# A change to a kernel

A Trainium2 kernel in raw Bass. Each change is traced through the code before it is run; then its result is given, and at the end why.

## The inputs

From the reference program:

~~~python
kernel_name = 'mk_decoder_preln_d2_seqx_r8_8f3ab1'
~~~

The reference program's inputs, by name, type and shape:

~~~text
x: float32 [32, 128, 128]
ctx_1024: float32 [32, 77, 128]
L0_attn_W_attn: float32 [128, 384]
L0_attn_b_attn: float32 [384]
L0_attn_W_proj: float32 [128, 128]
L0_attn_b_proj: float32 [128]
L0_xattn_ln1_w: float32 [128]
L0_xattn_ln1_b: float32 [128]
L0_xattn_ln2_w: float32 [128]
L0_xattn_ln2_b: float32 [128]
L0_xattn_Wq: float32 [128, 1024]
L0_xattn_Wkv: float32 [128, 2048]
L0_xattn_Wo: float32 [1024, 128]
L0_ffn_w_gate: float32 [384, 128]
L0_ffn_w_up: float32 [384, 128]
L0_ffn_w_down: float32 [128, 384]
L1_attn_w_qkv: float32 [384, 128]
L1_attn_w_out: float32 [128, 128]
L1_attn_b_out: float32 [128]
L1_xattn_Wq: float32 [128, 128]
L1_xattn_bq: float32 [128]
L1_xattn_Wkv: float32 [128, 256]
L1_xattn_bkv: float32 [256]
L1_xattn_Wproj: float32 [128, 128]
L1_xattn_bproj: float32 [128]
L1_ffn_gate_w: float32 [64, 128]
L1_ffn_gate_bias: float32 [64]
L1_ffn_eg_w: float32 [64, 64, 128]
L1_ffn_eu_w: float32 [64, 64, 128]
L1_ffn_ed_w: float32 [64, 128, 64]
L1_ffn_sg_w: float32 [128, 128]
L1_ffn_su_w: float32 [128, 128]
L1_ffn_sd_w: float32 [128, 128]
~~~

## The kernel

This version passes the check below. Parts that the changes do not touch are left out, as marked.

~~~python
from contextlib import ExitStack
import concourse.bass as bass
import numpy as np
from concourse import mybir
F32 = mybir.dt.float32
BF16 = mybir.dt.bfloat16
F32R = mybir.dt.float32r
ALU = mybir.AluOpType
ACT = mybir.ActivationFunctionType
AX = mybir.AxisListType
B, T, C, L = 32, 128, 128, 77
H, D = 16, 8
HC, NC = 4, 4
XH, XD = 16, 64
XC = XH // 2
VSTEP = 128 + D
EPS = 1e-5
MASKED = -1e30
class Names:
    pass
def wait(engine, semaphore, value):
    if not isinstance(value, int) or value > 0:
        engine.wait_ge(semaphore, value)
def exists(b):
    return not isinstance(b, int) or 0 <= b < B
def over_sequences(engine, body):
    body(0, 0)
    body(1, 1)
    with engine.Fori(1, B // 2 - 1) as i:
        body(2 * i, 0)
        body(2 * i + 1, 1)
    body(B - 2, 0)
    body(B - 1, 1)
def tok(t, b):
    if isinstance(b, int):
        return t[:, b * 128:(b + 1) * 128]
    return t[:, bass.ds(b * 128, 128)]
def one(t, b, p=128):
    if isinstance(b, int):
        return t[0:p, b:b + 1]
    return t[0:p, bass.ds(b, 1)]
class Attention:
    def __init__(self, keys, cross, first_value, split_weights, mask, wq, wk, wv, wo, bq, bk, bv, base):
        self.keys, self.cross, self.first_value, self.split_weights = keys, cross, first_value, split_weights
        self.mask, self.wq, self.wk, self.wv, self.wo = mask, wq, wk, wv, wo
        self.bq, self.bk, self.bv, self.base = bq, bk, bv, base
class AttentionSemaphores:
    def __init__(self, sem, stage):
# ... lines 49 to 52 left out
        self.projected = sem(f"{stage}_projected")
        self.keys = sem(f"{stage}_keys")
        self.values = sem(f"{stage}_values")
        self.scores = sem(f"{stage}_scores")
        self.maxed = sem(f"{stage}_maxed")
        self.exped = sem(f"{stage}_exped")
        self.probs_t = sem(f"{stage}_probs_t")
        self.probs_s = sem(f"{stage}_probs_s")
        self.weighted = sem(f"{stage}_weighted")
        self.recips = sem(f"{stage}_recips")
        self.recips_t = sem(f"{stage}_recips_t")
        self.recips_s = sem(f"{stage}_recips_s")
        self.heads_out = sem(f"{stage}_heads_out")
        self.projected_out = sem(f"{stage}_projected_out")
        self.updated = sem(f"{stage}_updated")
        self.own = sem(f"{stage}_own")
        self.measured = sem(f"{stage}_measured")
def attention_tensor(pe, nc, m, s, a):
    nk = a.keys
    def transpose_inputs(b, u):
        pe.wait_ge(s.normed, b + 1)
        wait(pe, s.keys, NC * b)
        last = nc.tensor.transpose(m.front[:, 0:128], m.xn[:, u, :], m.ident[:])
        if a.cross:
            pe.wait_ge(s.copied[u], 16 + 8 * (b - u))
            last = nc.tensor.transpose(m.front[:, 128:256], m.cs[:, u, :], m.ident[:])
        last.then_inc(s.transposed, 1)
    def project(b, u):
        pe.wait_ge(s.inputs_t, b + 1)
        x_t = m.xt[:, u, 0:128]
        kv_t = m.xt[:, u, 128:256] if a.cross else x_t
        nc.tensor.matmul(m.front[:, 128:256], a.wq, x_t, start=True, stop=True)
        nc.tensor.matmul(m.front[:, 256:384], a.wk, kv_t, start=True, stop=True)
        last = nc.tensor.matmul(m.front[:, 384:512], kv_t, a.wv, start=True, stop=True)
        if a.first_value:
            last = nc.tensor.matmul(m.front[:, 0:1], a.wv, m.xt[:, u, 0:1], start=True, stop=True)
        last.then_inc(s.projected, 1)
    def scores(b, u, c):
        j = NC * b + c
        pe.wait_ge(s.keys, j + 1)
        wait(pe, s.exped, j - 1)
        bank = m.score[c % 2][:, 0:HC * nk]
        if a.mask is not None:
            nc.tensor.matmul(bank, m.ident_b[:], a.mask(c), start=True, stop=False)
        kx = m.kx[:, u, HC * c:HC * c + HC, 0:nk]
        nc.tensor.matmul(bank, m.q[:, u, :], kx, start=a.mask is None, stop=True).then_inc(s.scores, 1)
    def transpose_probs(b, u, c):
        j = NC * b + c
        pe.wait_ge(s.exped, j + 1)
        wait(pe, s.probs_s, j - 1)
        for h in range(HC):
            last = nc.tensor.transpose(m.flip[c % 2][:, h * 128:h * 128 + 128], m.p[:, c % 2, h, :],
                                       m.ident[:])
        last.then_inc(s.probs_t, 1)
    def weigh(b, u, c):
        j = NC * b + c
        if c == 0:
            pe.wait_ge(s.values, b + 1)
            wait(pe, s.updated, b - 1)
        pe.wait_ge(s.probs_s, j + 1)
        for h in range(HC):
            g = HC * c + h
            last = nc.tensor.matmul(m.out[u][:, 0:128], m.vx[:, u, g * 128:g * 128 + 128],
                                    m.pt[:, c % 2, h, :], start=g == 0, stop=g == H - 1)
        last.then_inc(s.weighted, 1)
    def transpose_recips(b, u):
        pe.wait_ge(s.recips, b + 1)
        nc.tensor.transpose(m.out[u][:, 128:256], m.rx[:], m.ident[:]).then_inc(s.recips_t, 1)
    def project_out(b, u):
        pe.wait_ge(s.heads_out, b + 1)
        nc.tensor.matmul(m.out[u][:, 256:384], m.ot[:, u, :], a.wo, start=True, stop=True)\
            .then_inc(s.projected_out, 1)
    def body(b, u):
        for c in range(NC):
            transpose_probs(b, u, c)
            if c == 0 and exists(b + 1):
                transpose_inputs(b + 1, 1 - u)
            if c < 2:
                scores(b, u, c + 2)
            elif exists(b + 1):
                scores(b + 1, 1 - u, c - 2)
            if c == 0 and exists(b + 1):
                project(b + 1, 1 - u)
            if c == 0 and exists(b - 1):
                transpose_recips(b - 1, 1 - u)
            weigh(b, u, c)
            if c == 1 and exists(b - 1):
                project_out(b - 1, 1 - u)
    pe.wait_ge(m.s.weights, m.weights_in)
    transpose_inputs(0, 0)
    project(0, 0)
    scores(0, 0, 0)
    scores(0, 0, 1)
    over_sequences(pe, body)
    transpose_recips(B - 1, 1)
    project_out(B - 1, 1)
def attention_scalar(act, nc, m, s, a):
    def copy_inputs(b, u):
        act.wait_ge(s.transposed, b + 1)
        w = 256 if a.cross else 128
        nc.scalar.copy(m.xt[:, u, 0:w], m.front[:, 0:w]).then_inc(s.inputs_t, 1)
    def exponentials(b, u, c):
        j = NC * b + c
        act.wait_ge(s.maxed, j + 1)
        wait(act, s.probs_t, j - 1)
        for h in range(HC):
            last = nc.scalar.activation(m.p[:, c % 2, h, 0:a.keys],
                                        m.score[c % 2][:, h * a.keys:(h + 1) * a.keys], ACT.Exp,
                                        bias=m.nmax[:, c % 2, h:h + 1],
                                        accum_out=m.sums[:, u, HC * c + h:HC * c + h + 1])
        last.then_inc(s.exped, 1)
    def copy_probs(b, u, c):
        j = NC * b + c
        act.wait_ge(s.probs_t, j + 1)
        wait(act, s.weighted, j - 1)
        nc.scalar.copy(m.pt[:, c % 2, :, :].rearrange("p h t -> p (h t)"), m.flip[c % 2][:])\
            .then_inc(s.probs_s, 1)
    def copy_recips(b, u):
        act.wait_ge(s.recips_t, b + 1)
        nc.scalar.copy(m.rs[:, u, :], m.out[u][:, 128:256]).then_inc(s.recips_s, 1)
    def body(b, u):
        for c in range(NC):
            if c == 0 and exists(b + 1):
                copy_inputs(b + 1, 1 - u)
            copy_probs(b, u, c)
            if c < NC - 1:
                exponentials(b, u, c + 1)
            elif exists(b + 1):
                exponentials(b + 1, 1 - u, 0)
            if c == 0 and exists(b - 1):
                copy_recips(b - 1, 1 - u)
    copy_inputs(0, 0)
    exponentials(0, 0, 0)
    over_sequences(act, body)
    copy_recips(B - 1, 1)
def attention_vector(dve, nc, m, s, a):
    def normalise(b, u):
        wait(dve, s.transposed, b - 1)
        nc.vector.tensor_scalar(m.xn[:, u, :], tok(m.x, b), one(m.rstd, b), one(m.shift, b),
                                ALU.mult, ALU.add).then_inc(s.normed, 1)
    def queries(b, u):
        dve.wait_ge(s.projected, b + 1)
        nc.vector.tensor_scalar(m.q[:, u, :], m.front[:, 128:256], a.bq, float(D) ** -0.5,
                                ALU.add, ALU.mult)
    def keys(b, u, c):
        rows = slice(32 * c, 32 * c + 32)
        k = m.front[rows, 256:256 + a.keys].unsqueeze(1).broadcast_to([32, HC, a.keys])
        own = m.own_rows[rows, :].unsqueeze(2).broadcast_to([32, HC, a.keys])
        nc.vector.scalar_tensor_tensor(m.kx[rows, u, HC * c:HC * c + HC, 0:a.keys], k, a.bk[rows, :],
                                       own, ALU.add, ALU.mult).then_inc(s.keys, 1)
    def values(b, u):
        wide = m.vx[:, u, :].rearrange("p (h e) -> p h e", e=VSTEP)[:, :, 0:D]
        nc.vector.tensor_copy(wide, m.front[:, 384:512].rearrange("p (h d) -> p h d", d=D))\
            .then_inc(s.values, 1)
    def first_value(b, u):
        if a.first_value:
            wait(dve, s.heads_out, b - 1)
            nc.vector.tensor_copy(m.v0[:, u:u + 1], m.front[:, 0:1])
    def maxima(b, u, c):
        j = NC * b + c
        dve.wait_ge(s.scores, j + 1)
        nc.vector.tensor_reduce(m.nmax[:, c % 2, :],
                                m.score[c % 2][:, 0:HC * a.keys].rearrange("p (h k) -> p h k", h=HC),
                                AX.X, ALU.max, negate=True).then_inc(s.maxed, 1)
    def reciprocals(b, u):
        dve.wait_ge(s.exped, NC * b + NC)
        wait(dve, s.recips_t, b)
        nc.vector.reciprocal(m.rx[:].rearrange("p (h d) -> p h d", d=D),
                             m.sums[:, u, :].unsqueeze(2).broadcast_to([128, H, D]))\
            .then_inc(s.recips, 1)
    def heads_out(b, u):
        dve.wait_ge(s.recips_s, b + 1)
        dve.wait_ge(s.weighted, NC * b + NC)
        nc.vector.tensor_tensor(m.ot1[:], m.out[u][:, 0:128], m.rs[:, u, :], ALU.mult)\
            .then_inc(s.own, 1)
        dve.wait_ge(s.own, b + 1)
        extra = m.v0[:, u:u + 1] if a.first_value else a.bv
        nc.vector.tensor_scalar(m.ot[:, u, :], m.ot1[:], extra, None, ALU.add).then_inc(s.heads_out, 1)
    def update(b, u):
        dve.wait_ge(s.projected_out, b + 1)
        dve.wait_ge(s.based, b + 1)
        nc.vector.tensor_tensor(tok(m.x, b), m.out[u][:, 256:384], tok(m.x, b), ALU.add)\
            .then_inc(s.updated, 1)
    def statistics(b):
        dve.wait_ge(s.updated, b + 1)
        nc.vector.bn_stats(m.stats[:, b, :] if isinstance(b, int) else
                           m.stats[:, bass.ds(b, 1), :].rearrange("p a k -> p (a k)"), tok(m.x, b))\
            .then_inc(s.measured, 1)
    def body(b, u):
        for c in range(NC):
            if c < 2:
                maxima(b, u, c + 2)
            elif exists(b + 1):
                maxima(b + 1, 1 - u, c - 2)
            if c == 0 and exists(b - 1):
                reciprocals(b - 1, 1 - u)
            if c == 0 and exists(b + 1):
                queries(b + 1, 1 - u)
                keys(b + 1, 1 - u, 0)
                values(b + 1, 1 - u)
            if c == 1 and exists(b - 1):
                heads_out(b - 1, 1 - u)
            if c == 1 and exists(b + 1):
                first_value(b + 1, 1 - u)
            if c < 3 and exists(b + 1):
                keys(b + 1, 1 - u, c + 1)
            if c == 2 and exists(b - 1):
                update(b - 1, 1 - u)
            if c == 3 and exists(b - 1):
                statistics(b - 1)
            if c == 3 and exists(b + 2):
                normalise(b + 2, u)
    normalise(0, 0)
    normalise(1, 1)
    queries(0, 0)
    first_value(0, 0)
    for c in range(NC):
        keys(0, 0, c)
    values(0, 0)
    maxima(0, 0, 0)
    maxima(0, 0, 1)
    over_sequences(dve, body)
    reciprocals(B - 1, 1)
    heads_out(B - 1, 1)
    update(B - 1, 1)
    statistics(B - 1)
    dve.wait_ge(s.measured, B)
def attention_pool(pool, nc, m, s, a):
    def body(b, u):
        pool.wait_ge(s.normed, b + 1)
        nc.gpsimd.tensor_tensor(tok(m.x, b), tok(m.x, b), a.base, ALU.add).then_inc(s.based, 1)
        if a.split_weights:
            split_experts(pool, nc, m, m.es, b, u)
    over_sequences(pool, body)
def split_experts(pool, nc, m, s, k, u):
    at = slice(k * 128, k * 128 + 128) if isinstance(k, int) else bass.ds(k * 128, 128)
    pool.wait_ge(s.raw[u], 16 + 8 * (k - u))
    nc.gpsimd.tensor_copy(m.w_hi[:, :, at], m.raw[:, u, 0:3, :]).then_inc(s.split_hi, 1)
    if not (isinstance(k, int) and k == B):
        nc.gpsimd.tensor_copy(m.pick[:, at], m.raw[:, u, 3, :])
    pool.wait_ge(s.split_hi, k + 1)
    nc.gpsimd.tensor_tensor(m.w_lo[:, :, at], m.raw[:, u, 0:3, :], m.w_hi[:, :, at].bitcast(F32),
                            ALU.subtract).then_inc(s.split, 1)
class WideSemaphores:
    def __init__(self, sem, stage):
# ... lines 298 to 313 left out
        self.probs_s = sem(f"{stage}_probs_s")
        self.weighted = sem(f"{stage}_weighted")
        self.heads_s = sem(f"{stage}_heads_s")
        self.projected_out = sem(f"{stage}_projected_out")
        self.updated = sem(f"{stage}_updated")
        self.scaled = sem(f"{stage}_scaled")
        self.summed = sem(f"{stage}_summed")
        self.measured = sem(f"{stage}_measured")
KW = T + L
def wide_tensor(pe, nc, m, s):
    def weight_products(left, right, banks, made, saved):
        for g in range(4):
            wait(pe, saved, g - 1)
            for k in range(4):
                h = 4 * g + k
                last = nc.tensor.matmul(banks[g % 2][:, 128 * k:128 * k + 128], left[:, h, :],
                                        right[:, h, :], start=True, stop=True)
            last.then_inc(made, 1)
    def transpose_inputs(b, u):
        pe.wait_ge(s.latents, b + 1)
        pe.wait_ge(s.contexts, b + 1)
        wait(pe, s.inputs_t, b)
        nc.tensor.transpose(m.front[:, 0:128], m.kv[:, u, 0, :], m.ident[:])
        nc.tensor.transpose(m.front[:, 128:256], m.kv[:, u, 1, :], m.ident[:]).then_inc(s.transposed, 1)
    def ask(b, u, c):
        j = XC * b + c
        if c == 0:
            pe.wait_ge(s.inputs_t, b + 1)
        wait(pe, s.queries, j)
        for k in range(2):
            last = nc.tensor.matmul(m.ask[:, 128 * k:128 * k + 128], m.score_w[:, 2 * c + k, :],
                                    m.kvt[:, u, 0:T], start=True, stop=True)
        last.then_inc(s.asked, 1)
    def scores(b, u, c):
        j = XC * b + c
        pe.wait_ge(s.queries, j + 1)
        wait(pe, s.exped, j - 1)
        for k in range(2):
            last = nc.tensor.matmul(m.score[c % 2][:, KW * k:KW * k + KW],
                                    m.qs[:, c % 2, 128 * k:128 * k + 128], m.kvt[:, u, 0:KW],
                                    start=True, stop=True)
        last.then_inc(s.scores, 1)
    def transpose_probs(b, u, c):
        j = XC * b + c
        pe.wait_ge(s.probs, j + 1)
        wait(pe, s.probs_s, j)
        for part in range(2):
            for k in range(2):
                at = 256 * part + 128 * k
                last = nc.tensor.transpose(m.flip[0][:, at:at + 128],
                                           m.pw[:, c % 2, k, 128 * part:128 * part + 128], m.ident[:])
        last.then_inc(s.probs_t, 1)
    def weigh(b, u, c):
        j = XC * b + c
        pe.wait_ge(s.probs_s, j + 1)
        wait(pe, s.heads_s, j)
        for part in range(2):
            last = nc.tensor.matmul(m.mix[:, 0:256], m.kv[:, u, part, :],
                                    m.pwt[:, c % 2, 256 * part:256 * part + 256],
                                    start=part == 0, stop=part == 1)
        last.then_inc(s.weighted, 1)
    def project_out(b, u, c):
        j = XC * b + c
        if c == 0:
            wait(pe, s.updated, b - 1)
        pe.wait_ge(s.heads_s, j + 1)
        for k in range(2):
            last = nc.tensor.matmul(m.out[u][:, 0:128], m.us[:, c % 2, 128 * k:128 * k + 128],
                                    m.out_w[:, 2 * c + k, :], start=c == 0 and k == 0,
                                    stop=c == XC - 1 and k == 1)
        last.then_inc(s.projected_out, 1)
    def body(b, u):
        for c in range(XC):
            transpose_probs(b, u, c)
            if c < XC - 2:
                scores(b, u, c + 2)
            elif exists(b + 1):
                scores(b + 1, 1 - u, c + 2 - XC)
            weigh(b, u, c)
            if c == 1 and exists(b + 1):
                transpose_inputs(b + 1, 1 - u)
            if c < XC - 3:
                ask(b, u, c + 3)
            elif exists(b + 1):
                ask(b + 1, 1 - u, c + 3 - XC)
            if c > 0:
                project_out(b, u, c - 1)
            elif exists(b - 1):
                project_out(b - 1, 1 - u, XC - 1)
    pe.wait_ge(m.s.wide_in, m.wide_loads)
    weight_products(m.wq_t, m.wk_t, m.score, s.score_weights, s.score_saved)
    weight_products(m.wv_t, m.wo_r, m.flip, s.out_weights, s.out_saved)
    transpose_inputs(0, 0)
    pe.wait_ge(s.score_saved, 4)
    pe.wait_ge(s.out_saved, 4)
    ask(0, 0, 0)
    ask(0, 0, 1)
    scores(0, 0, 0)
    ask(0, 0, 2)
    scores(0, 0, 1)
    over_sequences(pe, body)
    project_out(B - 1, 1, XC - 1)
def wide_scalar(act, nc, m, s):
    def copy_inputs(b, u):
        act.wait_ge(s.transposed, b + 1)
        nc.scalar.copy(m.kvt[:, u, :], m.front[:, 0:256]).then_inc(s.inputs_t, 1)
    def copy_queries(b, u, c):
        j = XC * b + c
        act.wait_ge(s.asked, j + 1)
        wait(act, s.scores, j - 1)
        nc.scalar.copy(m.qs[:, c % 2, :], m.ask[:, 0:256]).then_inc(s.queries, 1)
    def exponentials(b, u, c):
        j = XC * b + c
        act.wait_ge(s.maxed, j + 1)
        wait(act, s.probs, j - 1)
        for k in range(2):
            last = nc.scalar.activation(m.ew[:, c % 2, k, :], m.score[c % 2][:, KW * k:KW * k + KW],
                                        ACT.Exp, bias=m.nmax[:, c % 2, k:k + 1],
                                        accum_out=m.sums[:, c % 2, k:k + 1])
        last.then_inc(s.exped, 1)
    def copy_probs(b, u, c):
        j = XC * b + c
        act.wait_ge(s.probs_t, j + 1)
        wait(act, s.weighted, j - 1)
        nc.scalar.copy(m.pwt[:, c % 2, :], m.flip[0][:]).then_inc(s.probs_s, 1)
    def body(b, u):
        for c in range(XC):
            copy_probs(b, u, c)
            if c < XC - 1:
                exponentials(b, u, c + 1)
            elif exists(b + 1):
                exponentials(b + 1, 1 - u, 0)
            if c == 1 and exists(b + 1):
                copy_inputs(b + 1, 1 - u)
            if c < XC - 3:
                copy_queries(b, u, c + 3)
            elif exists(b + 1):
                copy_queries(b + 1, 1 - u, c + 3 - XC)
    for g in range(4):
        act.wait_ge(s.score_weights, g + 1)
        nc.scalar.mul(m.score_w[:, 4 * g:4 * g + 4, :].rearrange("p h c -> p (h c)"), m.score[g % 2][:],
                      float(XD) ** -0.5).then_inc(s.score_saved, 1)
    for g in range(4):
        act.wait_ge(s.out_weights, g + 1)
        nc.scalar.copy(m.out_w[:, 4 * g:4 * g + 4, :].rearrange("p h c -> p (h c)"), m.flip[g % 2][:])\
            .then_inc(s.out_saved, 1)
    copy_inputs(0, 0)
    copy_queries(0, 0, 0)
    copy_queries(0, 0, 1)
    copy_queries(0, 0, 2)
    exponentials(0, 0, 0)
    over_sequences(act, body)
def wide_vector(dve, nc, m, s):
    def normalise(b, u):
        wait(dve, s.latents, b - 1)
        wait(dve, s.contexts, b - 1)
        nc.vector.tensor_scalar(m.xn[:, u, :], tok(m.x, b), one(m.rstd, b), one(m.shift, b),
                                ALU.mult, ALU.add)
        nc.vector.tensor_scalar(m.cs[0:L, u, :], tok(m.ctx, b)[0:L], one(m.crstd, b, L),
                                one(m.cshift, b, L), ALU.mult, ALU.add).then_inc(s.normed, 1)
    def maxima(b, u, c):
        j = XC * b + c
        dve.wait_ge(s.scores, j + 1)
        nc.vector.tensor_reduce(m.nmax[:, c % 2, 0:2],
                                m.score[c % 2][:, 0:2 * KW].rearrange("p (h k) -> p h k", h=2),
                                AX.X, ALU.max, negate=True).then_inc(s.maxed, 1)
    def probabilities(b, u, c):
        j = XC * b + c
        dve.wait_ge(s.exped, j + 1)
        nc.vector.reciprocal(m.rw[:, c % 2, :], m.sums[:, c % 2, 0:2]).then_inc(s.summed, 1)
        dve.wait_ge(s.summed, j + 1)
        wait(dve, s.probs_t, j - 1)
        for k in range(2):
            last = nc.vector.tensor_scalar(m.pw[:, c % 2, k, 0:KW], m.ew[:, c % 2, k, :],
                                           m.rw[:, c % 2, k:k + 1], None, ALU.mult)
        last.then_inc(s.probs, 1)
    def copy_heads(b, u, c):
        j = XC * b + c
        dve.wait_ge(s.weighted, j + 1)
        wait(dve, s.projected_out, j - 1)
        nc.vector.tensor_copy(m.us[:, c % 2, :], m.mix[:, 0:256]).then_inc(s.heads_s, 1)
    def update(b, u):
        dve.wait_ge(s.projected_out, XC * (b + 1))
        nc.vector.tensor_tensor(tok(m.x, b), m.out[u][:, 0:128], tok(m.x, b), ALU.add)\
            .then_inc(s.updated, 1)
    def statistics(b):
        dve.wait_ge(s.updated, b + 1)
        nc.vector.bn_stats(m.stats[:, b, :] if isinstance(b, int) else
                           m.stats[:, bass.ds(b, 1), :].rearrange("p a k -> p (a k)"), tok(m.x, b))\
            .then_inc(s.measured, 1)
    def body(b, u):
        for c in range(XC):
            if c < XC - 1:
                probabilities(b, u, c + 1)
            elif exists(b + 1):
                probabilities(b + 1, 1 - u, 0)
            if c < XC - 2:
                maxima(b, u, c + 2)
            elif exists(b + 1):
                maxima(b + 1, 1 - u, c + 2 - XC)
            copy_heads(b, u, c)
            if c == 1 and exists(b - 1):
                update(b - 1, 1 - u)
            if c == 2 and exists(b + 2):
                normalise(b + 2, u)
            if c == 3 and exists(b - 1):
                statistics(b - 1)
    normalise(0, 0)
    normalise(1, 1)
    maxima(0, 0, 0)
    maxima(0, 0, 1)
    probabilities(0, 0, 0)
    over_sequences(dve, body)
    update(B - 1, 1)
    statistics(B - 1)
    dve.wait_ge(s.measured, B)
def wide_pool(pool, nc, m, s):
    def body(b, u):
        pool.wait_ge(s.normed, b + 1)
        wait(pool, s.weighted, XC * (b - 1))
        nc.gpsimd.tensor_tensor(m.xa[:], m.xn[:, u, :], m.affine[:, 0, :], ALU.mult).then_inc(s.scaled, 1)
        nc.gpsimd.tensor_tensor(m.ca[0:L], m.cs[0:L, u, :], m.affine[0:L, 2, :], ALU.mult)\
            .then_inc(s.scaled, 1)
        pool.wait_ge(s.scaled, 2 * b + 2)
        nc.gpsimd.tensor_tensor(m.kv[:, u, 0, :], m.xa[:], m.affine[:, 1, :], ALU.add).then_inc(s.latents, 1)
        nc.gpsimd.tensor_tensor(m.kv[0:L, u, 1, :], m.ca[0:L], m.affine[0:L, 3, :], ALU.add)\
            .then_inc(s.contexts, 1)
        pool.wait_ge(s.latents, b + 1)
        pool.wait_ge(s.contexts, b + 1)
    over_sequences(pool, body)
FI, FT = 384, 3
GB = 4
G = B // GB
QW = 1024
QMAX, WQMAX, QBLOCK = 32767.0, 7.0, 32
MAGIC = 1.5 * 2.0 ** 23
class FeedForwardSemaphores:
    def __init__(self, sem, stage):
# ... lines 552 to 568 left out
        self.hidden_out = sem(f"{stage}_hidden_out")
        self.updated = sem(f"{stage}_updated")
(SX, IX, SU, FU, SG, FG, S2, F2, SO, FO) = range(10)
def quantised_weights(nc, m, link, w, sc, n_blocks):
# ... lines 573 to 584 left out
def ffn_vector(dve, nc, m, s, link):
    col = lambda k: m.scal[:, k:k + 1]
    def global_max(parts, n):
        nc.vector.tensor_reduce(m.lmax[:, n:n + 1], parts, AX.X, ALU.max).then_inc(s.local_max, 1)
        dve.wait_ge(s.all_max, n + 1)
        return m.gmax[:, n:n + 1]
    def scale_of(maximum, factors, k):
        link(nc.vector.tensor_scalar(m.tmp[:, 0:1], maximum, factors, None, ALU.mult))
        link(nc.vector.tensor_scalar(col(k), m.tmp[:, 0:1], 1.0 / QMAX, 1e-12, ALU.mult, ALU.max))
        link(nc.vector.reciprocal(m.tmp[:, 1:2], col(k)))
        link(nc.vector.tensor_scalar(col(k + 1), m.tmp[:, 1:2], factors, None, ALU.mult))
# ... lines 596 to 605 left out
    def round_inputs(g):
        wait(dve, s.transposed, g)
        cols = (m.xq[:, g * 512:(g + 1) * 512] if isinstance(g, int) else m.xq[:, bass.ds(g * 512, 512)])
        nc.vector.tensor_scalar(m.rq[:], cols, col(IX), MAGIC, ALU.mult, ALU.add).then_inc(s.step, 1)
        dve.wait_ge(s.step, g + 1)
        nc.vector.tensor_scalar(m.rq2[:], m.rq[:], MAGIC, None, ALU.subtract).then_inc(s.rounded, 1)
    def group_max(g):
        dve.wait_ge(s.copied, 2 * FT * (g + 1))
        for t, src in ((0, m.up), (1, m.gate)):
            view = src[:].rearrange("p (n k) -> p n k", n=FT)
            cols = view[:, :, g * 512:(g + 1) * 512] if isinstance(g, int) else view[:, :, bass.ds(g * 512, 512)]
            at = t * 32 + 3 * g
            dst = m.amax[:, at:at + FT] if isinstance(g, int) else m.amax[:, bass.ds(at, FT)]
            last = nc.vector.tensor_reduce(dst, cols, AX.X, ALU.max, apply_absolute_value=True)
        last.then_inc(s.reduced, 1)
# ... lines 621 to 630 left out
    def block(t, i):
        view = t[:].rearrange("p (n k) -> p n k", n=FT)
        return view[:, :, bass.ds(i * QW, QW)]
# ... lines 634 to 669 left out
    def round_hidden(i):
        gate = block(m.gate, i)
        nc.vector.tensor_scalar(gate, gate, col(FO), MAGIC, ALU.mult, ALU.add).then_inc(s.gates, 1)
        dve.wait_ge(s.gates, 7 * steps + i + 1)
        nc.vector.tensor_scalar(m.hq[:].rearrange("p (n k) -> p n k", n=FT), gate, MAGIC, None,
                                ALU.subtract).then_inc(s.hidden, 1)
    with dve.Fori(0, steps) as i:
        round_hidden(i)
        for q in range(QW // 128):
            dve.wait_ge(s.hidden_out, (QW // 128) * i + q + 1)
            x = tok(m.x, (QW // 128) * i + q)
            nc.vector.scalar_tensor_tensor(x, m.bank[q % 4][:, 0:128], col(SO), x, ALU.mult, ALU.add)\
                .then_inc(s.updated, 1)
    dve.wait_ge(s.updated, B)
    with dve.Fori(0, B) as b:
        nc.vector.bn_stats(m.stats[:, bass.ds(b, 1), :].rearrange("p a k -> p (a k)"),
# ... lines 686 to 705 left out
def ffn_tensor(pe, nc, m, s):
# ... lines 707 to 715 left out
    def group(g):
        pe.wait_ge(s.rounded, g + 1)
        wait(pe, s.rounded_t, g)
        for q in range(GB):
            last = nc.tensor.transpose(m.bank[6][:, q * 128:q * 128 + 128], m.rq2[:, q * 128:q * 128 + 128],
                                       m.ident[:])
        last.then_inc(s.transposed, 1)
        pe.wait_ge(s.rounded_t, g + 1)
        for t in range(2 * FT):
            wait(pe, s.copied, 2 * FT * (g - 1) + t + 1)
            nc.tensor.matmul(m.bank[t][:], m.wug_t[:, t * 128:t * 128 + 128], m.rqt[:],
                             start=True, stop=True).then_inc(s.projected, 1)
# ... lines 728 to 733 left out
    def step(i):
        pe.wait_ge(s.hidden, i + 1)
        for q in range(per):
            wait(pe, s.updated, per * i + q - 3)
            for t in range(FT):
                last = nc.tensor.matmul(m.bank[q % 4][:, 0:128], hq[:, t, q * 128:q * 128 + 128],
                                        m.wdn_t[:, t * 128:t * 128 + 128], start=t == 0, stop=t == FT - 1)
            last.then_inc(s.hidden_out, 1)
# ... lines 742 to 744 left out
def ffn_pool(pool, nc, m, s):
    for n in range(5):
        pool.wait_ge(s.local_max, n + 1)
        nc.gpsimd.partition_all_reduce(m.gmax[:, n:n + 1], m.lmax[:, n:n + 1], 128,
                                       bass.bass_isa.ReduceOp.max).then_inc(s.all_max, 1)
E, EK, EG, EGK = 64, 6, 8, 4
NT = E // 2 + 1
LAG = 3
class ExpertSemaphores:
    def __init__(self, sem, stage):
# ... lines 755 to 774 left out
        self.out_t = sem(f"{stage}_out_t")
        self.updated = sem(f"{stage}_updated")
def moe_tensor(pe, nc, m, s):
    def transpose_inputs(g):
        pe.wait_ge(s.normed, g + 1)
        for q in range(GB):
            last = nc.tensor.transpose(m.misc[:, q * 128:q * 128 + 128], m.xg[:, q, :], m.ident[:])
        last.then_inc(s.x_t, 1)
    def logits(g):
        pe.wait_ge(s.x_f, g + 1)
        for q in range(GB):
            last = nc.tensor.matmul(m.misc[:, q * E:q * E + E], m.xf[:, q * 128:q * 128 + 128],
                                    m.gate_w[:], start=True, stop=True)
        last.then_inc(s.logits, 1)
    def transpose_shares(g):
        pe.wait_ge(s.routed, g + 1)
        for q in range(GB):
            last = nc.tensor.transpose(m.misc[:, q * 128:q * 128 + 128], m.share[:, q, :].bitcast(F32),
                                       m.ident[:])
        last.then_inc(s.shares_t, 1)
    def three(bank, w_hi, w_lo, x_hi, x_lo, first=True, last=True):
        nc.tensor.matmul(bank, w_hi, x_hi, start=first, stop=False)
        nc.tensor.matmul(bank, w_hi, x_lo, start=False, stop=False)
        return nc.tensor.matmul(bank, w_lo, x_hi, start=False, stop=last)
    def project(g, u, k):
        n, tile = NT * g + k, slice(128 * k, 128 * k + 128)
        if k == 0:
            pe.wait_ge(s.x_hi, g + 1)
            pe.wait_ge(s.x_lo, g + 1)
            pe.wait_ge(s.shares, g + 1)
        wait(pe, s.silus, n - 1)
        x_hi, x_lo = m.x_hi[:, u, :], m.x_lo[:, u, :]
        three(m.gate_bank[(k + u) % 2][:], m.w_hi[:, 0, tile], m.w_lo[:, 0, tile], x_hi, x_lo)\
            .then_inc(s.gated, 1)
        wait(pe, s.products, n - 1)
        three(m.up_bank[(k + u) % 2][:], m.w_hi[:, 1, tile], m.w_lo[:, 1, tile], x_hi, x_lo)\
            .then_inc(s.upped, 1)
        if k < NT - 1:
            wait(pe, s.hiddens, n - 1)
            nc.tensor.matmul(m.share_bank[(k + u) % 2][:], m.pick[:, tile], m.share_t[:, u, :],
                             start=True, stop=True).then_inc(s.shared_out, 1)
    def project_down(g, k):
        n, tile = NT * g + k, slice(128 * k, 128 * k + 128)
        if k == 0:
            wait(pe, s.out_s, g)
        pe.wait_ge(s.los, n + 1)
        three(m.out_bank[:], m.w_hi[:, 2, tile], m.w_lo[:, 2, tile], m.h_hi[:, k % 3, :], m.h_lo[:, k % 3, :],
              first=k == 0, last=k == NT - 1).then_inc(s.downed, 1)
    def transpose_output(g):
        pe.wait_ge(s.out_s, g + 1)
        for q in range(GB):
            last = nc.tensor.transpose(m.misc[:, q * 128:q * 128 + 128], m.ys[:, q * 128:q * 128 + 128],
                                       m.ident[:])
        last.then_inc(s.out_t, 1)
    def body(g, u):
        before, after = group_exists(g - 1), group_exists(g + 1)
        for k in range(NT):
            project(g, u, k)
            if k >= LAG:
                project_down(g, k - LAG)
            elif before:
                project_down(g - 1, k - LAG + NT)
            if k == 4 and before:
                transpose_output(g - 1)
            if k == 7 and after:
                wait(pe, s.updated, GB * g)
                transpose_inputs(g + 1)
            if k == 9 and after:
                logits(g + 1)
            if k == 29 and after:
                transpose_shares(g + 1)
# ... lines 846 to 852 left out
def group_exists(g):
    return not isinstance(g, int) or 0 <= g < G
def over_groups(engine, body):
    body(0, 0)
    body(1, 1)
    with engine.Fori(1, G // 2 - 1) as i:
        body(2 * i, 0)
        body(2 * i + 1, 1)
    body(G - 2, 0)
    body(G - 1, 1)
def moe_scalar(act, nc, m, s):
    def copy_inputs(g):
        act.wait_ge(s.x_t, g + 1)
        wait(act, s.x_lo, g)
        nc.scalar.copy(m.xf[:], m.misc[:]).then_inc(s.x_f, 1)
    def routing_scores(g):
        act.wait_ge(s.logits, g + 1)
        nc.scalar.activation(m.sg[:], m.misc[:, 0:GB * E], ACT.Sigmoid).then_inc(s.scores, 1)
    def copy_shares(g, u):
        act.wait_ge(s.shares_t, g + 1)
        nc.scalar.copy(m.share_t[:, u, :], m.misc[:]).then_inc(s.shares, 1)
    def silu(g, u, k):
        n = NT * g + k
        act.wait_ge(s.gated, n + 1)
        wait(act, s.products, n - 1)
        nc.scalar.activation(m.sl[:, (k + u) % 2, :], m.gate_bank[(k + u) % 2][:], ACT.Silu)\
            .then_inc(s.silus, 1)
    def high_part(g, u, k):
        n = NT * g + k
        act.wait_ge(s.hiddens, n + 1)
        wait(act, s.downed, n - 2)
        nc.scalar.copy(m.h_hi[:, k % 3, :], m.h[:, (k + u) % 2, :]).then_inc(s.his, 1)
    def copy_output(g):
        act.wait_ge(s.downed, NT * (g + 1))
        nc.scalar.copy(m.ys[:], m.out_bank[:]).then_inc(s.out_s, 1)
    def body(g, u):
        before, after = group_exists(g - 1), group_exists(g + 1)
        for k in range(NT):
            silu(g, u, k)
            if k > 0:
                high_part(g, u, k - 1)
            elif before:
                high_part(g - 1, 1 - u, NT - 1)
            if k == 2 and before:
                copy_output(g - 1)
            if k == 7 and after:
                copy_inputs(g + 1)
            if k == 9 and after:
                routing_scores(g + 1)
            if k == 29 and after:
                copy_shares(g + 1, 1 - u)
    copy_inputs(0)
    routing_scores(0)
    copy_shares(0, 0)
# ... lines 907 to 909 left out
ROUTE_STEPS = 16
def moe_vector(dve, nc, m, s):
    def normalise(g):
        wait(dve, s.x_t, g)
        for q in range(GB):
            b = GB * g + q
            last = nc.vector.tensor_scalar(m.xg[:, q, :], tok(m.x, b), one(m.rstd, b), one(m.shift, b),
                                           ALU.mult, ALU.add)
        last.then_inc(s.normed, 1)
    def split_inputs(g, u):
        dve.wait_ge(s.x_f, g + 1)
        nc.vector.tensor_copy(m.x_hi[:, u, :], m.xf[:]).then_inc(s.x_hi, 1)
    rows = lambda t, n: t[:].rearrange("p (q n) -> p q n", n=n)
    def wide(t, n):
        return t.unsqueeze(2).broadcast_to([128, GB, n])
    def route(g, n):
        at = ROUTE_STEPS * g + n
        wait(dve, m.s.route, at)
        if n == 0:
            dve.wait_ge(s.scores, g + 1)
            last = nc.vector.tensor_tensor(rows(m.sc, E), rows(m.sg, E),
                                           m.gate_b[:].unsqueeze(1).broadcast_to([128, GB, E]), ALU.add)
        elif n == 1:
            last = nc.vector.tensor_reduce(m.gs[:], m.sc[:].rearrange("p (n k) -> p n k", k=E // EG),
                                           AX.X, ALU.max)
        elif n == 2:
            nc.vector.memset(m.tmp[:, 7:8], 0.0)
            for q in range(GB):
                last = nc.vector.max(m.g8[:, q, :], m.gs[:, q * EG:q * EG + EG])
        elif n == 3:
            least = m.g8[:, :, EGK - 1:EGK].broadcast_to([128, GB, EG])
            nc.vector.tensor_tensor(rows(m.ga, EG), rows(m.gs, EG), least, ALU.is_gt)
            last = nc.vector.tensor_tensor(rows(m.ge, EG), rows(m.gs, EG), least, ALU.is_equal)
        elif n == 4:
            nc.vector.tensor_reduce(m.na[:], rows(m.ga, EG), AX.X, ALU.add)
            last = nc.vector.tensor_tensor_scan(m.gp[:], m.fresh_g[:], m.ge[:], 0.0, ALU.mult, ALU.add)
        elif n == 5:
            last = nc.vector.tensor_tensor(rows(m.gq, EG), rows(m.gp, EG), wide(m.na[:], EG), ALU.add)
        elif n == 6:
            last = nc.vector.scalar_tensor_tensor(m.gp[:], m.gq[:], float(EGK), m.ge[:], ALU.is_le,
                                                  ALU.mult)
        elif n == 7:
            last = nc.vector.tensor_tensor(m.gq[:], m.gp[:], m.ga[:], ALU.add)
        elif n == 8:
# ... lines 954 to 981 left out
    def split_shares(g):
        dve.wait_ge(m.s.route, ROUTE_STEPS * (g + 1))
        wait(dve, s.shares_t, g)
        nc.vector.tensor_copy(m.share[:, :, 0:E], rows(m.w, E)).then_inc(m.s.halves, 1)
        dve.wait_ge(m.s.halves, g + 1)
        nc.vector.tensor_tensor(m.share[:, :, E:2 * E], rows(m.w, E), m.share[:, :, 0:E].bitcast(F32),
                                ALU.subtract).then_inc(s.routed, 1)
    def product(g, u, k):
        n = NT * g + k
        dve.wait_ge(s.upped, n + 1)
        dve.wait_ge(s.silus, n + 1)
        nc.vector.tensor_tensor(m.h1[:, (k + u) % 2, :], m.up_bank[(k + u) % 2][:],
                                m.sl[:, (k + u) % 2, :], ALU.mult).then_inc(s.products, 1)
    def hidden(g, u, k):
        n = NT * g + k
        dve.wait_ge(s.products, n + 1)
        wait(dve, s.los, n - 1)
        here = (k + u) % 2
        if k < NT - 1:
            dve.wait_ge(s.shared_out, (NT - 1) * g + k + 1)
            nc.vector.tensor_tensor(m.h[:, here, :], m.share_bank[here][:], m.h1[:, here, :], ALU.mult)\
                .then_inc(s.hiddens, 1)
        else:
            nc.vector.tensor_copy(m.h[:, here, :], m.h1[:, here, :]).then_inc(s.hiddens, 1)
    def update(g):
        dve.wait_ge(s.out_t, g + 1)
        for q in range(GB):
            x = tok(m.x, GB * g + q)
            nc.vector.tensor_tensor(x, m.misc[:, q * 128:q * 128 + 128], x, ALU.add)\
                .then_inc(s.updated, 1)
    def body(g, u):
        before, after = group_exists(g - 1), group_exists(g + 1)
        for k in range(NT):
            product(g, u, k)
            if k > 0:
                hidden(g, u, k - 1)
            elif before:
                hidden(g - 1, 1 - u, NT - 1)
            if k == 2 and after:
                normalise(g + 1)
            if k == 5 and before:
                update(g - 1)
            if k == 8 and after:
                split_inputs(g + 1, 1 - u)
            if 11 <= k < 11 + ROUTE_STEPS and after:
                route(g + 1, k - 11)
            if k == 27 and after:
                split_shares(g + 1)
# ... lines 1030 to 1038 left out
    def split_inputs(g, u):
        pool.wait_ge(s.x_hi, g + 1)
        wait(pool, s.logits, g + 1)
        nc.gpsimd.tensor_tensor(m.x_lo[:, u, :], m.xf[:], m.x_hi[:, u, :].bitcast(F32), ALU.subtract)\
            .then_inc(s.x_lo, 1)
    def low_part(g, u, k):
        n = NT * g + k
        pool.wait_ge(s.his, n + 1)
        nc.gpsimd.tensor_tensor(m.h_lo[:, k % 3, :], m.h[:, (k + u) % 2, :],
                                m.h_hi[:, k % 3, :].bitcast(F32), ALU.subtract).then_inc(s.los, 1)
    def body(g, u):
        for k in range(NT):
            if k > 0:
                low_part(g, u, k - 1)
            elif group_exists(g - 1):
                low_part(g - 1, 1 - u, NT - 1)
            if k == 10 and group_exists(g + 1):
                split_inputs(g + 1, 1 - u)
# ... lines 1057 to 1060 left out
    def __init__(self, dve, semaphore):
        self.dve, self.semaphore, self.count = dve, semaphore, 0
    def __call__(self, instruction):
        self.count += 1
        instruction.then_inc(self.semaphore, 1)
        self.dve.wait_ge(self.semaphore, self.count)
def inverse_root(nc, m, s, link, n, value, out, p):
    dve = link.dve
    dve.wait_ge(s.rooted, n)
    link(nc.vector.reciprocal(m.r0[0:p], m.root[0:p]))
    link(nc.vector.tensor_tensor(m.t0[0:p], m.r0[0:p], m.r0[0:p], ALU.mult))
    link(nc.vector.tensor_tensor(m.t0[0:p], m.t0[0:p], value, ALU.mult))
    link(nc.vector.tensor_scalar(m.t0[0:p], m.t0[0:p], -0.5, 1.5, ALU.mult, ALU.add))
    link(nc.vector.tensor_tensor(out, m.r0[0:p], m.t0[0:p], ALU.mult))
def norm_vector(nc, m, s, link, n, stats, rstd, shift, p=128):
    st = stats[0:p]
    link(nc.vector.tensor_tensor(m.t0[0:p], st[:, :, 1], st[:, :, 4], ALU.subtract))
    link(nc.vector.tensor_tensor(m.t0[0:p], m.t0[0:p], m.t0[0:p], ALU.mult))
    link(nc.vector.tensor_tensor(m.t1[0:p], st[:, :, 2], st[:, :, 5], ALU.add))
    link(nc.vector.tensor_scalar(m.t1[0:p], m.t1[0:p], 1.0 / C, None, ALU.mult))
    link(nc.vector.scalar_tensor_tensor(m.var[0:p], m.t0[0:p], 0.25, m.t1[0:p], ALU.mult, ALU.add))
    nc.vector.tensor_scalar(m.vare[0:p], m.var[0:p], EPS, None, ALU.add).then_inc(s.to_root, 1)
    inverse_root(nc, m, s, link, n, m.vare[0:p], rstd[0:p], p)
    link(nc.vector.tensor_tensor(m.t0[0:p], st[:, :, 1], st[:, :, 4], ALU.add))
    link(nc.vector.scalar_tensor_tensor(shift[0:p], m.t0[0:p], -0.5, rstd[0:p], ALU.mult, ALU.mult))
def renorm_vector(nc, m, s, link, n):
    link(nc.vector.tensor_tensor(m.t0[:], m.rstd[:], m.rstd[:], ALU.mult))
    link(nc.vector.tensor_tensor(m.t0[:], m.t0[:], m.var[:], ALU.mult))
    nc.vector.tensor_scalar(m.vare[:], m.t0[:], EPS, None, ALU.add).then_inc(s.to_root, 1)
    inverse_root(nc, m, s, link, n, m.vare[:], m.t1[:], 128)
    link(nc.vector.tensor_tensor(m.rstd[:], m.rstd[:], m.t1[:], ALU.mult))
    link(nc.vector.tensor_tensor(m.shift[:], m.shift[:], m.t1[:], ALU.mult))
def root_scalar(act, nc, m, s, n, p=128):
    act.wait_ge(s.to_root, n)
    nc.scalar.activation(m.root[0:p], m.vare[0:p], ACT.Sqrt).then_inc(s.rooted, 1)
def program(nc, io, out):
    arena = ExitStack()
    with arena:
        def sem(name):
            return arena.enter_context(nc.semaphore(name))
        def placer(stack):
            def sb(name, shape, dtype=F32):
                return stack.enter_context(nc.sbuf_tensor(name, shape, dtype))
            return sb
# ... lines 1105 to 1241 left out
        m.bank = bank = [arena.enter_context(nc.psum_tensor(f"bank{i}", [128, 512], F32)) for i in range(8)]
# ... lines 1243 to 1277 left out
        def row(name, p=128):
            return io[name].rearrange("(a c) -> a c", a=1).broadcast_to([p, io[name].shape[0]])
# ... lines 1280 to 1302 left out
        with nc.Block() as block:
            @block.sync
            def _(sp):
# ... lines 1306 to 1316 left out
                def load_experts(k, u):
                    wait(sp, m.es.split, k - 1)
                    src = io["experts"][k] if isinstance(k, int) else io["experts"][bass.ds(k, 1)].rearrange("a p n c -> p (a n) c")
                    sp.dma_start(m.raw[:, u, :, :], src).then_inc(m.es.raw[u], 16)
# ... lines 1321 to 1323 left out
                def load_context(b, u):
                    wait(sp, s4.transposed, b - 1)
                    src = io["ctx_1024"][b] if isinstance(b, int) else io["ctx_1024"][bass.ds(b, 1)].rearrange("a t c -> t (a c)")
                    sp.dma_start(m.cs[0:L, u, :], src).then_inc(s4.copied[u], 16)
                sp.wait_ge(s3.updated, B)
                over_sequences(sp, load_context)
                with sp.Fori(0, G) as g:
                    sp.wait_ge(s5.updated, GB * g + GB)
                    sp.dma_start(out[bass.ds(g * GB, GB)].rearrange("b t c -> t b c"),
                                 x_view[:, bass.ds(g * GB, GB), :]).then_inc(m.s.stored, 16)
                sp.wait_ge(m.s.stored, 16 * G)
            @block.gpsimd
            def _(pool):
# ... lines 1337 to 1340 left out
                attention_pool(pool, nc, m, s0, attn0)
                pool.wait_ge(s0.updated, B)
                for t in (m.kv, m.pw):
                    nc.gpsimd.memset(t[:], 0.0).then_inc(m.s.zeros, 1)
# ... lines 1345 to 1347 left out
                ffn_pool(pool, nc, m, s2)
                pool.wait_ge(s2.updated, B)
                for t in (m.kx, m.vx):
                    nc.gpsimd.memset(t[:], 0.0).then_inc(m.s.zeros, 1)
                attention_pool(pool, nc, m, s3, attn1)
                split_experts(pool, nc, m, m.es, B, 0)
                pool.wait_ge(s3.updated, B)
                nc.gpsimd.memset(m.p[:], 0.0).then_inc(m.s.zeros, 1)
                attention_pool(pool, nc, m, s4, cross)
# ... lines 1357 to 1407 left out
            def _(pe):
                pe.wait_ge(m.s.weights, m.weights_in)
                pe.wait_ge(m.s.zeros, 4)
                attention_tensor(pe, nc, m, s0, attn0)
                pe.wait_ge(m.s.wide_in, m.wide_loads)
                wide_tensor(pe, nc, m, s1)
                ffn_tensor(pe, nc, m, s2)
                attention_tensor(pe, nc, m, s3, attn1)
                attention_tensor(pe, nc, m, s4, cross)
                pe.wait_ge(m.es.split, B + 1)
                moe_tensor(pe, nc, m, s5)
def constants():
# ... lines 1420 to 1427 left out
    def fresh(n):
        return np.tile((np.arange(GB * n) % n != 0).astype(np.float32), (128, 1))
# ... lines 1430 to 1434 left out
    def columns(name):
        return w[name].reshape(-1, 128).T
    def up(a, shared):
        return np.concatenate([a.reshape(E // 2, 128, C), shared[None]]).transpose(0, 2, 1)
# ... lines 1439 to 1450 left out
USED_AS_GIVEN = ("x", "ctx_1024", "L0_attn_W_attn", "L0_attn_W_proj", "L0_attn_b_proj", "L0_xattn_Wo",
# ... lines 1452 to 1454 left out
def kernel(**inputs):
# ... lines 1456 to 1463 left out
    io = {n[3:]: nc.dram_tensor(n, a.shape, mybir.dt.from_np(a.dtype), kind="ExternalInput").ap()
          for n, a in arrays.items()}
    out = nc.dram_tensor("out_dram", (B, T, C), F32, kind="ExternalOutput").ap()
# ... lines 1467 to 1469 left out
~~~

## The check

Each version is built for the chip and then run in the instruction-level simulator with its race detector on. The run must end, and the outputs must be finite and agree with the reference within bounds. A version can fail by a data race, a semaphore race, a deadlock, NaN or inf, wrong values, a read of memory that it has not written, or a refusal by the build. The simulator fills memory that was never written with NaN and refuses most reads of bytes that still belong to an earlier tile.

## Change 1, to the kernel above

~~~diff
--- before.py
+++ after.py
@@ -108,7 +108,7 @@
         j = NC * b + c
         if c == 0:
             pe.wait_ge(s.values, b + 1)
-            wait(pe, s.updated, b - 1)
+            wait(pe, s.heads_out, b - 1)
         pe.wait_ge(s.probs_s, j + 1)
         for h in range(HC):
             g = HC * c + h
@@ -120,30 +120,36 @@
         nc.tensor.transpose(m.out[u][:, 128:256], m.rx[:], m.ident[:]).then_inc(s.recips_t, 1)
     def project_out(b, u):
         pe.wait_ge(s.heads_out, b + 1)
+        wait(pe, s.updated, b - 1)
         nc.tensor.matmul(m.out[u][:, 256:384], m.ot[:, u, :], a.wo, start=True, stop=True)\
             .then_inc(s.projected_out, 1)
     def body(b, u):
         for c in range(NC):
             transpose_probs(b, u, c)
             if c == 0 and exists(b + 1):
-                transpose_inputs(b + 1, 1 - u)
+                project(b + 1, 1 - u)
             if c < 2:
                 scores(b, u, c + 2)
             elif exists(b + 1):
                 scores(b + 1, 1 - u, c - 2)
-            if c == 0 and exists(b + 1):
-                project(b + 1, 1 - u)
+            if c == 3 and exists(b + 2):
+                transpose_inputs(b + 2, u)
+            if c > 0:
+                weigh(b, u, c - 1)
+            elif exists(b - 1):
+                weigh(b - 1, 1 - u, NC - 1)
             if c == 0 and exists(b - 1):
                 transpose_recips(b - 1, 1 - u)
-            weigh(b, u, c)
-            if c == 1 and exists(b - 1):
+            if c == 3 and exists(b - 1):
                 project_out(b - 1, 1 - u)
     pe.wait_ge(m.s.weights, m.weights_in)
     transpose_inputs(0, 0)
     project(0, 0)
     scores(0, 0, 0)
     scores(0, 0, 1)
+    transpose_inputs(1, 1)
     over_sequences(pe, body)
+    weigh(B - 1, 1, NC - 1)
     transpose_recips(B - 1, 1)
     project_out(B - 1, 1)
 def attention_scalar(act, nc, m, s, a):
@@ -172,17 +178,18 @@
         nc.scalar.copy(m.rs[:, u, :], m.out[u][:, 128:256]).then_inc(s.recips_s, 1)
     def body(b, u):
         for c in range(NC):
-            if c == 0 and exists(b + 1):
-                copy_inputs(b + 1, 1 - u)
-            copy_probs(b, u, c)
             if c < NC - 1:
                 exponentials(b, u, c + 1)
             elif exists(b + 1):
                 exponentials(b + 1, 1 - u, 0)
+            copy_probs(b, u, c)
+            if c == 3 and exists(b + 2):
+                copy_inputs(b + 2, u)
             if c == 0 and exists(b - 1):
                 copy_recips(b - 1, 1 - u)
     copy_inputs(0, 0)
     exponentials(0, 0, 0)
+    copy_inputs(1, 1)
     over_sequences(act, body)
     copy_recips(B - 1, 1)
 def attention_vector(dve, nc, m, s, a):
@@ -201,6 +208,7 @@
         nc.vector.scalar_tensor_tensor(m.kx[rows, u, HC * c:HC * c + HC, 0:a.keys], k, a.bk[rows, :],
                                        own, ALU.add, ALU.mult).then_inc(s.keys, 1)
     def values(b, u):
+        wait(dve, s.weighted, NC * (b - 1))
         wide = m.vx[:, u, :].rearrange("p (h e) -> p h e", e=VSTEP)[:, :, 0:D]
         nc.vector.tensor_copy(wide, m.front[:, 384:512].rearrange("p (h d) -> p h d", d=D))\
             .then_inc(s.values, 1)
@@ -240,28 +248,29 @@
             .then_inc(s.measured, 1)
     def body(b, u):
         for c in range(NC):
+            if c == 0 and exists(b - 1):
+                reciprocals(b - 1, 1 - u)
             if c < 2:
                 maxima(b, u, c + 2)
             elif exists(b + 1):
                 maxima(b + 1, 1 - u, c - 2)
-            if c == 0 and exists(b - 1):
-                reciprocals(b - 1, 1 - u)
+            if c == 2 and exists(b - 1):
+                heads_out(b - 1, 1 - u)
+            if c == 2 and exists(b + 1):
+                first_value(b + 1, 1 - u)
             if c == 0 and exists(b + 1):
                 queries(b + 1, 1 - u)
-                keys(b + 1, 1 - u, 0)
+            if c < 3 and exists(b + 1):
+                keys(b + 1, 1 - u, c)
+            if c == 2 and exists(b + 1):
+                keys(b + 1, 1 - u, 3)
+            if c == 1 and exists(b + 1):
                 values(b + 1, 1 - u)
-            if c == 1 and exists(b - 1):
-                heads_out(b - 1, 1 - u)
-            if c == 1 and exists(b + 1):
-                first_value(b + 1, 1 - u)
-            if c < 3 and exists(b + 1):
-                keys(b + 1, 1 - u, c + 1)
-            if c == 2 and exists(b - 1):
+            if c == 2 and exists(b + 2):
+                normalise(b + 2, u)
+            if c == 3 and exists(b - 1):
                 update(b - 1, 1 - u)
-            if c == 3 and exists(b - 1):
                 statistics(b - 1)
-            if c == 3 and exists(b + 2):
-                normalise(b + 2, u)
     normalise(0, 0)
     normalise(1, 1)
     queries(0, 0)
@@ -389,17 +398,20 @@
                 scores(b, u, c + 2)
             elif exists(b + 1):
                 scores(b + 1, 1 - u, c + 2 - XC)
-            weigh(b, u, c)
-            if c == 1 and exists(b + 1):
+            if c > 0:
+                weigh(b, u, c - 1)
+            elif exists(b - 1):
+                weigh(b - 1, 1 - u, XC - 1)
+            if c == 2 and exists(b + 1):
                 transpose_inputs(b + 1, 1 - u)
             if c < XC - 3:
                 ask(b, u, c + 3)
             elif exists(b + 1):
                 ask(b + 1, 1 - u, c + 3 - XC)
-            if c > 0:
-                project_out(b, u, c - 1)
+            if c > 1:
+                project_out(b, u, c - 2)
             elif exists(b - 1):
-                project_out(b - 1, 1 - u, XC - 1)
+                project_out(b - 1, 1 - u, XC - 2 + c)
     pe.wait_ge(m.s.wide_in, m.wide_loads)
     weight_products(m.wq_t, m.wk_t, m.score, s.score_weights, s.score_saved)
     weight_products(m.wv_t, m.wo_r, m.flip, s.out_weights, s.out_saved)
@@ -412,6 +424,8 @@
     ask(0, 0, 2)
     scores(0, 0, 1)
     over_sequences(pe, body)
+    weigh(B - 1, 1, XC - 1)
+    project_out(B - 1, 1, XC - 2)
     project_out(B - 1, 1, XC - 1)
 def wide_scalar(act, nc, m, s):
     def copy_inputs(b, u):
@@ -511,8 +525,11 @@
                 maxima(b, u, c + 2)
             elif exists(b + 1):
                 maxima(b + 1, 1 - u, c + 2 - XC)
-            copy_heads(b, u, c)
-            if c == 1 and exists(b - 1):
+            if c > 0:
+                copy_heads(b, u, c - 1)
+            elif exists(b - 1):
+                copy_heads(b - 1, 1 - u, XC - 1)
+            if c == 2 and exists(b - 1):
                 update(b - 1, 1 - u)
             if c == 2 and exists(b + 2):
                 normalise(b + 2, u)
@@ -524,6 +541,7 @@
     maxima(0, 0, 1)
     probabilities(0, 0, 0)
     over_sequences(dve, body)
+    copy_heads(B - 1, 1, XC - 1)
     update(B - 1, 1)
     statistics(B - 1)
     dve.wait_ge(s.measured, B)
~~~

### Trace

1. Hunks in diff order.
   - Attention `weigh`: the c == 0 wait moves from `s.updated` to `s.heads_out` (out[u]).
   - `project_out` gains `wait(pe, s.updated, b - 1)`.
   - PE body: `project` runs before `scores`, `transpose_inputs(b + 2, u)` sits at c == 3, and `weigh` runs one slot late. `transpose_inputs(1, 1)` joins the prologue and a last `weigh` the epilogue (front, xt, out, vx, pt).
   - ACT body: `exponentials` before `copy_probs`; `copy_inputs(b + 2, u)` at c == 3; `copy_inputs(1, 1)` in the prologue.
   - `values`: new wait on `s.weighted`.
   - DVE attention body: reordered.
   - Wide PE: `weigh` one slot late, `transpose_inputs` from c == 1 to c == 2, `project_out` two slots late, plus an epilogue.
   - Wide DVE: `copy_heads` one slot late, `update` at c == 2, plus an epilogue.
   - `wide_scalar` and `wide_pool` have no hunk.

2. out[u] after the weaker wait. Can `weigh(b, 0)` write out[u] while `update(b-2)` still reads columns 256:384 of that bank? PE reaches `weigh(b, 0)` in slot 1, after `transpose_recips(b-1)` in slot 0, which waits for recips b. `reciprocals(b-1)` is at DVE slot 0 of b. In slot 3 of b-1, DVE ran `update(b-2)` and then `statistics(b-2)`, whose `dve.wait_ge(s.updated, b + 1)` holds DVE until that update is complete. For b = 5, update(3) is complete before recips reaches 5. The bank is free by then. `project_out(b-1)` waits for heads_out b, and heads_out itself waits for recips_s and for weighted 4b, so the other bank is ordered too.

3. vx, pt, p. `values(b+1)` overwrites vx[1-u], last read by `weigh(b-1, 3)`, now at PE slot 0 of b. The new wait asks for weighted 4b, exactly that matmul group. `copy_probs(j)` waits for weighted j-1, so weigh(j-2), the previous reader of the same pt half, is done. `exponentials(j+1)` waits for probs_t j, covering tp(j-1) on the same p half. These hold.

4. Progress of the attention stage, middle b.
   - PE slot 0 `project(b+1)` needs inputs_t b+2, given by ACT slot 3 of b-1.
   - PE slot 2 `scores(b+1, 0)` needs keys 4b+5 (DVE slot 0) and exped 4b+3 (ACT slot 1).
   - DVE slot 2 `heads_out(b-1)` needs weighted 4b and recips_s b, both from slot 0.
   - PE slot 3 `transpose_inputs(b+2)` needs keys 4b+8 and normed b+3, both DVE slot 2.
   - DVE slot 3 `update(b-1)` needs projected_out b, from PE slot 3, which waits on heads_out b and updated b-1.
   
   No cycle. At b = 30 and 31, `exists(b + 2)` is False; input 31 was transposed at b = 29. The epilogue gives weighted 128 for `heads_out(31)`.

5. front in steady state: `values(b+1)` (slot 1) and `first_value(b+1)` (slot 2) both stand ahead of `keys(b+1, 3)` on DVE, and the next transpose waits for keys 4(b+2). In the prologue the order is different: DVE issues keys(0, 0..3) and then `values(0, 0)`, which reads front[:, 384:512]. The new `transpose_inputs(1, 1)` writes front[:, 0:128] after normed 2 and keys 4 only. Does anything put it after values(0)? `scores(0, 0, 1)` waits for keys 2; nothing on PE waits for values or maxed there. Before the change, `transpose_probs(0, 0)` (exped 1, hence maxed 1, hence past values on DVE) stood ahead of it. So a PE write and a DVE read can meet in one 2 KiB bank, if front is one bank; the allocation line is not printed. The bytes are disjoint. The Trainium skill, on PSUM, states that a TensorE write and a VectorE read of one bank and quadrant at the same time collide even at disjoint columns. This is a possible fault, dependent on overlap in time. ACT's `copy_inputs(1, 1)` is safe from it, since `exponentials(0, 0, 0)` ahead of it waited for maxed 1.

6. Wide stage, `transpose_inputs` at c == 2. ACT's body is unchanged: slot 1 is `copy_probs(b, 1)`, `exponentials(b, 2)`, `copy_inputs(b + 1)`, then `copy_queries(b, 4)`. Numbers for b = 0:
   - ACT prologue copies queries 0, 1, 2: queries = 3. Slot 0 copies query 3: queries = 4.
   - ACT slot 1: copy_probs(0, 1) and exponentials(0, 2) can complete. Then `act.wait_ge(s.transposed, b + 1)` with argument 1 asks for transposed 2. Only `transpose_inputs(0)` has run, so transposed = 1.
   - PE slot 1: tp(0, 1), scores(0, 3) (queries 4, available), weigh(0, 0), ask(0, 4) (queries 4, available), then project_out(-1, 7) is skipped since b - 1 does not exist.
   - PE slot 2: `transpose_probs(0, 2)` needs probs 3, from exped 3, which ACT did supply, and probs_s 2, supplied. Then `scores(0, 0, 4)`: j = 4, `pe.wait_ge(s.queries, j + 1)` asks for queries 5.

7. Who can raise queries to 5? Only `copy_queries(0, 0, 4)`, which stands behind `copy_inputs(1, 1)` on ACT. Who can raise transposed to 2? Only `transpose_inputs(1, 1)`, which now stands behind `scores(0, 0, 4)` and `weigh(0, 0, 1)` in PE slot 2. Each engine processes its waits in program order, so neither passes: PE holds for queries 5 while ACT holds for transposed 2. Before the change PE issued the transpose in slot 1, ahead of that scores, which broke the circle. No timing avoids this.

8. Remaining wide pieces. `weigh(b, c-1)` waits for heads_s j, filled by `copy_heads` one slot late, and `project_out(c-2)` follows; `XC - 2 + c` gives 6 and 7 at c = 0 and 1. The DVE `update(b-1)` at c == 2 needs projected_out 8b, issued by PE in slot 1. These indices are sound, though the run would not get far enough to use most of them.

9. Weighing: the attention rewrite is ordered in its body, with one possible bank overlap in the prologue at an earlier time. The wide stage has a circular wait on every schedule, at its first sequence: ACT at transposed 2, PE at queries 5. The certain fault ranks first, so a deadlock is forecast, with a bank conflict as the alternative if the checker objects to the prologue overlap.

Verdict before the run: it deadlocks (chance of passing: 3 in 100).

### Result

The version failed with a data race.

~~~text
PsumBankConflict: PSUM bank conflict (core 0): PE WRITE(bank6) and the earlier DVE READ(bank6) both use PSUM bank 6, partitions 0-31, and nothing orders them: the earlier instruction is DVE instruction #99 and engine PE is only synchronized with DVE instructions through #98.
Prior Instruction I-4046 : DVE TensorCopy out=[dt.float32@vx_set:[[4352, 128], [136, 16], [1, 8]]] in=[dt.float32@bank6_set+384:[[512, 128], [1, 128]]]  update:S[attn0_values]++1
Current Instruction I-8411 :  PE Matmult wait:S[attn0_keys]>=4 out=[dt.float32@bank6_set:[[512, 128], [1, 128]]] in=[dt.float32@ident_set:[[128, 128], [1, 128]], dt.float32@xn_set+128:[[256, 128], [1, 128]]] start_tensor_calc=True stop_tensor_calc=True is_transpose=True tile_size=(128, 128) tile_position=(0, 0)  update:S[attn0_transposed]++1
~~~

## Trying a fix

Step 5 found this: I-8411 is `transpose_inputs(1, 1)`, waiting only for attn0_keys 4 (DVE #98); I-4046 is `values(0, 0)`, DVE #99, still reading bank6. PE must also wait for values 1. The circle of steps 6 and 7 also needs `copy_inputs` moved to slot 2.

~~~diff
--- before.py
+++ after.py
@@ -148,4 +148,5 @@
     scores(0, 0, 0)
     scores(0, 0, 1)
+    pe.wait_ge(s.values, 1)
     transpose_inputs(1, 1)
     over_sequences(pe, body)
@@ -458,5 +459,5 @@
             elif exists(b + 1):
                 exponentials(b + 1, 1 - u, 0)
-            if c == 1 and exists(b + 1):
+            if c == 2 and exists(b + 1):
                 copy_inputs(b + 1, 1 - u)
             if c < XC - 3:
~~~

`values(0, 0)` needs only projected 1, so the added wait ends and orders DVE #99 before the transpose. In the wide stage ACT issues `copy_queries(0, 0, 4)` in slot 1, so queries 5 no longer depends on transposed 2; `ask(b + 1, 1 - u, 0)` needs the new inputs only in slot 5. The remaining risk is a bank or buffer shared in left-out allocation lines, which the later `weigh` and `project_out` could meet; the printed counts otherwise agree. Chance of passing: 88 in 100.

The patched version passed the check.

The run confirms both hunks together, since the check passes through every stage; neither was tested alone, and the patched version was not run on a chip. The patch cures the fault, giving up only the overlap of `values(0, 0)` with the transpose in the same bank. "PE must also wait for values 1" and "also needs `copy_inputs` moved" are too strong: issuing `values(0, 0)` before the keys loop, or `transpose_inputs` back at `c == 1`, supplies those orders too.

## Why change 1 failed

The rule comes from the message and agrees with the Trainium skill on PSUM: accesses by two engines to one bank and quadrant must be ordered, even at disjoint columns. In the original kernel `transpose_probs(0, 0, 0)` stood ahead of the transpose and so protected the copy.

The second rule is that engines work through their waits in order, so a deadlock follows when each of two engines waits for an increment that stands behind the other's wait; it is enough that one of the two increments stands ahead.

A chip can be harmed: the skill says overlapping accesses raise `PSUM_COLLISION`, and colliding readers mostly get wrong data.

The trace in hindsight. Step 5 found the exact pair, but called it only "a possible fault, dependent on overlap in time", and step 9 ranked the later deadlock first. The race detector needs only a missing order, and step 5 had shown that none exists, so the report was certain if the bank was one. `attention_tensor(pe, nc, m, s0, attn0)` also precedes `wide_tensor(pe, nc, m, s1)`, so this fault is met first.

Step 5's doubt about the bank was fair, since the line that assigns `m.front` is not printed, but one bank was the likely reading: the transpose and matmul outputs fill `m.front` columns 0 to 511, and `bank` tensors are printed as `[128, 512]` F32, 2 KiB per partition. The message confirms it.

Step 4 has one wrong number: `project_out(b-1)` waits for updated b-2, not b-1, since `wait(pe, s.updated, b - 1)` is then evaluated for sequence b-1. Its conclusion of no cycle is unaffected.

The deadlock in steps 6 and 7 recounts correctly, but the failing run stopped before reaching it. The patched version does not have it, because `copy_queries(0, 0, 4)` is now issued in slot 1, before ACT's wait for the transpose.

To carry over. When a PSUM write is hoisted into a prologue, check that its semaphore wait, or one that its engine has already passed, covers every earlier read or write of that bank and quadrant by another engine in the prologue's own issue order, not only the loop body's. An unordered same-bank pair that is met earlier outranks a certain deadlock in a later stage, because the checker reports missing order, not measured overlap.
